# A change to a kernel

A Trainium2 kernel in raw Bass. Each change is traced through the code before it is run; then its result is given, and at the end why.

## The inputs

The reference program's inputs, by name, type and shape:

~~~text
L0_attn_x: float32 [8, 512, 128]
L0_attn_Wq: float32 [128, 128]
L0_attn_bq: float32 [128]
L0_attn_Wk: float32 [128, 128]
L0_attn_bk: float32 [128]
L0_attn_Wv: float32 [128, 128]
L0_attn_bv: float32 [128]
L0_attn_Wp: float32 [128, 128]
L0_attn_bp: float32 [128]
L0_attn_lambda_q1: float32 [8, 1, 8]
L0_attn_lambda_k1: float32 [8, 1, 8]
L0_attn_lambda_q2: float32 [8, 1, 8]
L0_attn_lambda_k2: float32 [8, 1, 8]
L0_ffn_router_weight: float32 [8, 128]
L0_ffn_ff_pre_act_weight: float32 [8, 512, 128]
L0_ffn_gate_weight: float32 [8, 512, 128]
L0_ffn_ff_post_act_weight: float32 [8, 128, 512]
L1_attn_W_K: float32 [16, 64, 128]
L1_attn_W_Q: float32 [16, 64, 128]
L1_attn_W_V: float32 [16, 64, 128]
L1_attn_W_O: float32 [128, 1024]
L1_ffn_router_w: float32 [128, 8]
L1_ffn_router_bias: float32 []
L1_ffn_gate_w: float32 [8, 128, 64]
L1_ffn_up_w: float32 [8, 128, 64]
L1_ffn_down_w: float32 [8, 64, 128]
L1_ffn_s_gate_w: float32 [128, 256]
L1_ffn_s_up_w: float32 [128, 256]
L1_ffn_s_down_w: float32 [256, 128]
~~~

## The kernel

This version passes the check below. Parts that the changes do not touch are left out, as marked.

~~~python
from collections import Counter
import numpy as np
import concourse.bass as bass
from concourse import mybir
from concourse.alu_op_type import AluOpType as ALU
F32 = mybir.dt.float32
F32R = mybir.dt.float32r
BF16 = mybir.dt.bfloat16
I32 = mybir.dt.int32
U32 = mybir.dt.uint32
ACT = mybir.ActivationFunctionType
AX = mybir.AxisListType
NB = 8
NT = 32
E = 8
# ... lines 16 to 25 left out
NG = 4 * NB
# ... lines 27 to 39 left out
        self.seen = {}
    def wait_ge(self, sem, value):
        if value > self.seen.get(sem.name, 0):
            self.e.wait_ge(sem, value)
            self.seen[sem.name] = value
class Signal:
    def __init__(self, nc, name, marks, step=1):
        self.sem = nc.alloc_semaphore(name)
        self.marks = list(marks)
        self.value = {m: step * (i + 1) for i, m in enumerate(self.marks)}
        self.no = {m: i for i, m in enumerate(self.marks)}
        self.step = step
        self.n = 0
    def inc(self, *mark):
        assert self.marks[self.n] == mark, (self.sem.name, self.marks[self.n], mark)
        self.n += 1
        return self.sem, self.step
    def at(self, *mark):
        return self.sem, self.value[mark]
class Chain:
# ... lines 60 to 62 left out
    def inc(self):
        self.n += 1
        return self.sem, 1
    def last(self):
# ... lines 67 to 71 left out
    def inc(self):
        self.n += 1
        return self.sem, 16
    def at(self, n):
        return self.sem, 16 * n
def schedule():
# ... lines 78 to 87 stand in the diff
        add("diff", b)
        yield
# ... lines 90 to 93 left out
    def route(b):
        add("ln", "r", b)
        yield
        add("apply", "r", b)
# ... lines 98 to 106 left out
        add("ahead", b)
        yield
        yield
        add("place", b)
# ... lines 111 to 113 left out
        for t in range(4):
            add("scatter", b, t)
            yield
    def table(h):
# ... lines 118 to 136 stand in the diff
            add("parts", Gr + 2)
        if b + 1 < NB:
# ... lines 139 to 162 stand in the diff
            elif at in (11, 12):
                for t in (0, 1):
                    add("scatter", p, 2 * at - 22 + t)
            elif at == 13:
                add("table", 0)
            elif at in (14, 15):
                add("weights", at - 14)
                add("rows", at - 14)
# ... lines 171 to 204 stand in the diff
        return JS if Gr + 2 < NG else (0, 1, 2, 3)
    for Gr in range(NG):
        b, g = Gr // 4, Gr % 4
        for kb in range(4):
            before = (Gr, kb - 1) if kb else (Gr - 1, 3)
            four = quarter(Gr + 2, kb) if Gr + 2 < NG else []
            for n, j in enumerate(order_of(Gr)):
                if n == 3:
                    if before[0] >= 0:
                        for i in order_of(before[0]):
                            add("pv", *before, i)
# ... lines 216 to 223 stand in the diff
                    add(*unit)
                if n >= 2:
# ... lines 226 to 231 left out
    for j in order_of(NG - 1):
        add("pv", NG - 1, 3, j)
    add("take", NG - 1)
    half = [0]
# ... lines 236 to 304 left out
        half[0] = 0
# ... lines 306 to 310 left out
        half[0] = 1
# ... lines 312 to 428 left out
def program(nc, T, out):
    order = schedule()
    def of(*kinds):
        if len(kinds) == 1:
            return [key for kind, key in order if kind == kinds[0]]
        return [(kind, *key) for kind, key in order if kind in kinds]
    PE, DVE, ACTE, POOL, SP = (Engine(e) for e in (nc.tensor, nc.vector, nc.scalar, nc.gpsimd, nc.sync))
    V, S, G, M, Q = nc.vector, nc.scalar, nc.gpsimd, nc.tensor, nc.sync
    def sb(name, shape, dt=F32):
        return nc.alloc_sbuf_tensor(name, shape, dt)
    def dram(name, shape, dt=F32):
        return nc.dram_tensor(name, shape, dt, kind="Internal").ap()
# ... lines 441 to 443 left out
    ar1r = nc.alloc_sbuf_tensor_at("ar1r", [128, 16384], F32R, offset=AR1_AT)
    x = sb("x", [128, NT, 128])
    identf = sb("identf", [128, 128])
    onesf = sb("onesf", [128, 128])
    ustrict = sb("ustrict", [128, 128])
# ... lines 449 to 453 left out
    lam = sb("lam", [8, 4, 8])
    lamw = sb("lamw", [8, 32])
    nlv = sb("nlv", [128, 1])
    warm = sb("warm", [128, 4])
    ar2 = sb("ar2", [128, 8192])
    xn = sb("xn", [128, 4, 128])
    xnT = [sb(f"xnT{i}", [128, 512]) for i in range(2)]
    ln_sets = [[sb(f"ln_{n}{i}", [128, *d]) for n, d in (("st", (4, 6)), ("mv", (4, 2)), ("ve", (4,)), ("rs", (4,)))]
# ... lines 462 to 464 left out
    misc = bank[3]
# ... lines 466 to 485 left out
    xs = [sb(f"xs{i}", [128, 4, 128]) for i in range(2)]
    xsT = sb("xsT", [128, 512])
    zrow = sb("zrow", [128, 512])
# ... lines 489 to 492 left out
    xT4 = sb("xT4", [128, 4096])
    rows_in = [dram(f"rows_in{h}", [E * LIST[h], 128]) for h in range(2)]
    rows_out = [dram(f"rows_out{h}", [ROWS[h] + 1, 128]) for h in range(2)]
# ... lines 496 to 517 stand in the diff
    wx = [t.rearrange("p (m f) -> p m f", m=3) for t in wx_at]
    xe = [ar1[:, 256 * i:256 * i + 256].rearrange("p (t d) -> p t d", d=128) for i in range(NWS)]
# ... lines 520 to 527 left out
    gat = [[ar2[:, 6656 + 256 * i + 128 * n:6784 + 256 * i + 128 * n] for n in range(2)] for i in range(NGR)]
    wqk = [res[:, :], oT[:, :]] + [att[i][:, :, :].rearrange("p t d -> p (t d)") for i in range(2)]
    zT = ar2[:, 0:4096].rearrange("p (r n) -> p r n", r=8)
    v1 = [ar1[:, 4096 * i:4096 * i + 4096].rearrange("p (k f) -> p k f", k=4) for i in range(2)]
# ... lines 532 to 551 left out
    c_pe, c_dve, c_act, c_pool = (Chain(nc, n) for n in ("own_pe", "own_dve", "own_act", "own_pool"))
    BY_ACT = ("turn", "shift", "at", "rturn", "place", "turn1", "rturn1")
    BY_DVE = ("q", "k", "v", "lam", "fin", "op", "logits", "table", "hit", "more", "tied", "heads", "op1", "down")
    misc_uses = []
    for kind, key in order:
# ... lines 557 to 562 left out
        elif kind in BY_ACT or kind in BY_DVE:
            misc_uses.append((kind, *key))
    s_full = Signal(nc, "misc_full", misc_uses)
    s_mact = Signal(nc, "misc_by_act", [m for m in misc_uses if m[0] in BY_ACT or m[0] == "turn4"
                                        or (m[0] == "v1" and m[3] == 1)])
    s_mdve = Signal(nc, "misc_by_dve", [m for m in misc_uses if m[0] in BY_DVE or (m[0] == "v1" and m[3] == 0)])
    misc_before = dict(zip(misc_uses[1:], misc_uses))
    def misc_free(*use):
        if use not in misc_before:
# ... lines 572 to 588 stand in the diff
    s_nlv = Signal(nc, "lam_exp", [("dve",)])
    s_lam = Signal(nc, "lam_act", [("act",)])
    s_sc = Signal(nc, "scores", of("scores"))
    s_mx = Signal(nc, "maxima", of("scores"))
    s_mp = Signal(nc, "max_parts", of("parts"))
# ... lines 594 to 641 left out
    a_x = [Load(nc, f"a_x{b}") for b in range(NB)]
    a_w0, a_rt, a_cst, a_w1, a_wqk, a_zr = (Load(nc, f"a_{n}") for n in ("w0", "rt", "cst", "w1", "wqk", "zr"))
    a_zq, a_st0 = Load(nc, "a_zq"), Load(nc, "a_st_first")
    a_dq, a_dk, a_dm, a_st, a_ones, a_ms, a_eo = (
# ... lines 646 to 652 left out
    def scattered(b):
        return a_sc[sc_ring(b)].at(8 if b == NB - 1 else 8 * (b // 2 + 1))
    def rows_in_of(p):
        return a_xe[p % NWS].at(sum(CH[PASSES[q][0]] // 128 for q in range(p % NWS, p + 1, NWS)))
# ... lines 657 to 664 stand in the diff
        return s_pv.at(4 * b + 3, 3, 3)
    def low_done(what, b):
# ... lines 667 to 669 left out
    def x_done(b, stage):
        if stage == "r":
            return s_mdve.at("op", b)
        if stage == "c":
            return s_comb.at(b, 3)
        return s_mdve.at("op1", b)
    def sync_program():
        def load(sem, dst, src):
            Q.dma_start(dst, src).then_inc(*sem.inc())
# ... lines 679 to 725 left out
        def shift(Gr):
# ... lines 727 to 731 left out
        def clear(b, half):
            SP.wait_ge(*s_id.at("zrow"))
            h, at = (1, 0) if b == NB - 1 else (0, 512 * b)
            rows = rows_in[h].rearrange("(e n) d -> e n d", e=E)[4 * half:4 * half + 4, at:at + 512, :]
# ... lines 736 to 749 left out
        mine = {"late": late, "q": q_rows, "k": k_rows, "shift": shift, "clear": clear,
# ... lines 751 to 756 left out
    def tensor_program():
# ... lines 758 to 763 left out
        def turn(b):
            PE.wait_ge(*s_norm.at("p", b))
            turned([xn[:, t, :] for t in range(4)], ("turn", b))
# ... lines 767 to 771 left out
        def k_rows(b):
            if b == 0:
                M.matmul(bank[0][:, :], w0[:, 1, :], xnT[0][:, :], start=True, stop=True).then_inc(*s_k0.inc(0))
                return
            PE.wait_ge(*misc_free("k", b))
            M.matmul(misc[:, :], w0[:, 1, :], xnT[b % 2][:, :], start=True, stop=True).then_inc(*s_full.inc("k", b))
        def v_rows(b):
# ... lines 779 to 784 left out
        def lam_():
            PE.wait_ge(*s_nlv.at("dve"))
            PE.wait_ge(*s_id.at("ones"))
            PE.wait_ge(*misc_free("lam"))
            M.matmul(misc[:, 0:1], onesf[0:8, :], lamw[:, 23:24], start=True, stop=True).then_inc(*s_full.inc("lam"))
        def scores(Gr, c):
            b, i, qb, a = Gr // 4, 2 * (Gr % 4) + c // 8, c % 8 // 2, c % 2
            n, rows = s_sc.no[Gr, c], slice(64 * a, 64 * a + 64)
            PE.wait_ge(*stacked(Gr))
            PE.wait_ge(*a_ones[b % 2].at(2))
            if n >= 3:
                PE.wait_ge(*s_mx.at(*s_mx.marks[n - 3]))
            M.matmul(bS[n % 3], qst[b % 2][rows, i, 128 * qb:128 * qb + 128], kst[b % 2][rows, i, :], start=True,
                     stop=True).then_inc(*s_sc.inc(Gr, c))
        def shift(Gr):
            i = Gr % 2
# ... lines 801 to 809 stand in the diff
            PE.wait_ge(*a_ones[b % 2].at(2))
            PE.wait_ge(*a_ms[Gr % 2].at(2 * (Gr // 2 + 1)))
            if n >= 3:
                PE.wait_ge(*s_ex.at(*s_ex.marks[n - 3]))
            if n == 0:
                PE.wait_ge(*s_kfree.at(0))
            M.matmul(bST[n % 3], kst[b % 2][rows, i, 128 * kb:128 * kb + 128], qst[b % 2][rows, i, :], start=True,
# ... lines 817 to 825 left out
        def fin(Gr):
            PE.wait_ge(*s_oT.at(Gr))
            turned([oT[:, 128 * t:128 * t + 128] for t in range(4)], ("fin", Gr))
        def at(b):
            PE.wait_ge(*s_diff.at(b))
            turned([att[b % 2][:, t, :] for t in range(4)], ("at", b))
        def op(b):
            PE.wait_ge(*s_mact.at("at", b))
# ... lines 834 to 838 left out
        def rturn(b):
            PE.wait_ge(*s_norm.at("r", b))
            turned([xs[b % 2][:, t, :] for t in range(4)], ("rturn", b))
        def logits(stage, b):
# ... lines 843 to 854 left out
        def place(b):
            h = int(b == NB - 1)
            ahead = rsum[:, 4 * b + h:4 * b + h + 4, :]
# ... lines 858 to 892 left out
        def outward(p):
# ... lines 894 to 899 left out
            else:
                PE.wait_ge(*s_ex.at(*s_ex.marks[-1]))
# ... lines 902 to 906 left out
        def spread(what):
            if what == "more":
                src, use = rs8[:, 68:76], ("more",)
                PE.wait_ge(*s_try.at("more"))
# ... lines 911 to 914 left out
            M.matmul(misc[:, 0:src.shape[-1]], onesf[:, :], src, start=True, stop=True).then_inc(*s_full.inc(*use))
        def tied():
            af = eq.rearrange("p e t -> p (e t)")
            PE.wait_ge(*s_tied.at("eq"))
            PE.wait_ge(*misc_free("tied"))
# ... lines 920 to 926 stand in the diff
            PE.wait_ge(*a_w1.at(7))
            lhs, rhs = xnT[b % 2][:, 128 * t:128 * t + 128], wv1[:, 512 * n:512 * n + 512]
            if b == 0 and n:
# ... lines 930 to 933 left out
                M.matmul(bank[2][:, :], lhs, rhs, start=True, stop=True).then_inc(*s_b2.inc(b, t, n))
            else:
                PE.wait_ge(*misc_free("v1", b, t, n))
                M.matmul(misc[:, :], lhs, rhs, start=True, stop=True).then_inc(*s_full.inc("v1", b, t, n))
        def heads(b, r, a):
            PE.wait_ge(*s_mact.at("turn1", b))
            PE.wait_ge(*a_wqk.at(4))
            PE.wait_ge(*misc_free("heads", b, r, a))
            k = r % 4
            M.matmul(misc[:, :], wqk[2 * a + r // 4][:, 128 * k:128 * k + 128], xnT[b % 2][:, :], start=True,
                     stop=True).then_inc(*s_full.inc("heads", b, r, a))
        def scores1(u):
            b, r, qb = UNITS[u]
            s, w, i = u % 2, 128 * (qb + 1), (8 * b + r) % 2
            if u % 4 == 0:
                PE.wait_ge(*s_mdve.at("heads", b, r, 1))
# ... lines 950 to 969 left out
        def values(pair, kb):
# ... lines 971 to 973 left out
            PE.wait_ge(*s_mdve.at("v1", b, 3, 0))
            if b:
                PE.wait_ge(*s_mact.at("v1", b, 3, 1))
# ... lines 977 to 980 left out
            for a in range(2):
                h = 2 * r + a
                w = pT4[i][:, 3 - kb, 128 * (kb + 1):640] if a else pT4[i][:, kb, 0:128 * (4 - kb)]
                ins = M.matmul(bank[2][64 * a:64 * a + 64, 128 * kb:512], v1[b % 2][:, kb, 64 * h:64 * h + 64], w,
                               start=(kb == 0), stop=(kb == 3))
            ins.then_inc(*s_v.inc(pair, kb))
        def op1(b):
            PE.wait_ge(*s_z.at(8 * b + 7, 3))
            PE.wait_ge(*misc_free("op1", b))
            for t in range(4):
                for r in range(8):
                    ins = M.matmul(misc[:, 128 * t:128 * t + 128], zT[:, r, 128 * t:128 * t + 128], wo1[:, r, :],
# ... lines 993 to 999 stand in the diff
            xt = xT4[:, 128 * t:128 * t + 128]
            PE.wait_ge(*s_mact.at("rturn1", t // 4))
# ... lines 1002 to 1005 left out
            M.matmul(pS[i][:, 0:512], xt, gw1[:, 0:512], start=True, stop=True)
            M.matmul(pS[i][:, 512:1024], xt, uw1[:, 0:512], start=True, stop=True).then_inc(*s_g.inc(t))
        def gate2(t):
# ... lines 1009 to 1015 left out
            M.matmul(bank[i][:, 256:512], xt, uw1[:, 512:768], start=True, stop=True).then_inc(*s_g2.inc(t))
# ... lines 1017 to 1039 left out
        mine = {"turn": turn, "q": q_rows, "k": k_rows, "v": v_rows, "lam": lam_, "scores": scores, "shift": shift,
# ... lines 1041 to 1048 left out
    def scalar_program():
        def turn(b):
            ACTE.wait_ge(*s_full.at("turn", b))
            if b >= 2:
                ACTE.wait_ge(*s_full.at("v", b - 2))
            S.copy(xnT[b % 2][:, :], misc[:, :]).then_inc(*s_mact.inc("turn", b))
# ... lines 1055 to 1060 left out
        def k_rows(b):
            if b == 0:
# ... lines 1063 to 1066 left out
                for a in (0, 2):
                    S.dma_start(dk[0][:, 8 * a:8 * a + 8, :], qkp[1][:, 0, :]).then_inc(*a_dk[0].inc())
                ACTE.wait_ge(*low_done("k", 0))
                S.dma_start(dk[0][:, 8:16, :], qkp[1][:, 1, :]).then_inc(*a_dk[0].inc())
# ... lines 1071 to 1073 left out
            S.activation(qkp[1][:, 0, :].bitcast(F32R), misc[:, :], ACT.Identity,
                         bias=bqk[:, 1:2]).then_inc(*s_hi.inc("k", b))
        def lam_():
            ACTE.wait_ge(*c_dve_lam)
            S.activation(lamw[:, 20:22], lamw[:, 18:20], ACT.Exp).then_inc(*s_lam.inc("act"))
# ... lines 1079 to 1087 stand in the diff
                S.dma_start(rows_out[h][ROWS[h]:ROWS[h] + 1, :], zrow[0:1, 0:128]).then_inc(*a_zr.inc())
        def shift(Gr):
            i = Gr % 2
# ... lines 1091 to 1097 stand in the diff
            S.activation(pt[n % NPT], bST[n % 3], ACT.Exp, scale=QK_SCALE).then_inc(*s_ex.inc(Gr, kb, j))
        def take(Gr):
            ACTE.wait_ge(*s_pv.at(Gr, 3, 3))
            if Gr:
                ACTE.wait_ge(*s_full.at("fin", Gr - 1))
            S.copy(oT[:, :], bO[:, :]).then_inc(*s_oT.inc(Gr))
        def at(b):
            ACTE.wait_ge(*s_full.at("at", b))
            if b:
                ACTE.wait_ge(*s_full.at("op", b - 1))
            S.copy(aT[:, :], misc[:, :]).then_inc(*s_mact.inc("at", b))
        def rturn(b):
            ACTE.wait_ge(*s_full.at("rturn", b))
            if b:
                ACTE.wait_ge(*s_full.at("logits", "r", b - 1))
            S.copy(xsT[:, :], misc[:, :]).then_inc(*s_mact.inc("rturn", b))
        def logits(stage, b):
            ACTE.wait_ge(*s_mdve.at("logits", stage, b))
            S.activation(rd[:, B4(b), :], rd[:, B4(b), :], ACT.Exp).then_inc(*s_lexp.inc(stage, b))
        def place(b):
            ACTE.wait_ge(*s_full.at("place", b))
            S.copy(flat(rpos, b), misc[:, 0:32]).then_inc(*s_mact.inc("place", b))
        def xturn(p):
# ... lines 1121 to 1124 left out
            S.copy(xeT[p % 2][:, 0:w], row_bank[:, 0:w]).then_inc(*s_xeT.inc(p))
# ... lines 1126 to 1129 left out
        def turn1(b):
# ... lines 1131 to 1174 left out
        def rturn1(b):
            ACTE.wait_ge(*s_full.at("rturn1", b))
            S.copy(xT4[:, 512 * b:512 * b + 512], misc[:, :]).then_inc(*s_mact.inc("rturn1", b))
        def gate(t):
# ... lines 1179 to 1184 left out
            S.activation(sr[i][:, 0:512], pS[i][:, 0:512], ACT.Silu).then_inc(*s_gs.inc(t))
        def gate2(t):
            i = t % 2
            ACTE.wait_ge(*s_g2.at(t))
            S.activation(sr[i][:, 512:768], bank[i][:, 0:256], ACT.Silu).then_inc(*s_gs2.inc(t))
        def turn4(t):
# ... lines 1191 to 1197 left out
            S.copy(aaT[i][:, 4:6, :],
                   misc[:, 0:256].rearrange("p (c n) -> p c n", c=2)).then_inc(*s_mact.inc("turn4", t))
        mine = {"turn": turn, "q": q_rows, "k": k_rows, "lam": lam_, "zero": zero, "consts": consts, "shift": shift,
                "exp": exp_, "take": take, "at": at, "rturn": rturn, "logits": logits, "place": place,
                "xturn": xturn, "hidden": hidden, "turn1": turn1, "v1": v1_, "warm": warm_,
                "exp1": exp1, "turnp": turnp, "values": values, "rturn1": rturn1, "gate": gate,
                "gate2": gate2, "turn4": turn4}
        for kind, key in order:
            if kind in mine:
                mine[kind](*key)
    c_dve_lam = (nc.alloc_semaphore("lam_min"), 1)
    LN_SET = {"p": 0, "c": 0, "r": 1, "d": 1}
    def vector_program():
        def after():
# ... lines 1212 to 1254 stand in the diff
            ins = V.scalar_tensor_tensor(qkp[n][:, 1, :].bitcast(F32R), src[:, :], bqk[:, n:n + 1], qkp[n][:, 0, :],
                                         ALU.add, ALU.subtract)
            ins.then_inc(*(s_kfree.inc(0) if (what, b) == ("k", 0) else s_mdve.inc(what, b)))
        def low(what, b):
            low_part(what, b, bank[0] if (what, b) == ("k", 0) else misc)
# ... lines 1260 to 1266 stand in the diff
                            bvp[:, 0, :].rearrange("p (h d) -> p h d", d=8)[:, None, :, :]
                            .broadcast_to([128, 4, 16, 8]), ALU.add).then_inc(*s_mdve.inc("v", b))
        def lam_():
            DVE.wait_ge(*a_w0.at(4))
            V.tensor_tensor(lamw[:, 0:16].rearrange("p (a d) -> p a d", a=2), lam[:, 0:4:2, :], lam[:, 1:4:2, :],
# ... lines 1272 to 1278 left out
            V.tensor_tensor(lamw[:, 22:23], lamw[:, 20:21], lamw[:, 21:22], ALU.subtract).then_inc(*c_dve.inc())
            after()
            V.tensor_scalar(lamw[:, 23:24], lamw[:, 22:23], 0.8, -1.0 / 8, ALU.add,
                            ALU.mult).then_inc(*s_nlv.inc("dve"))
            DVE.wait_ge(*s_full.at("lam"))
# ... lines 1284 to 1290 stand in the diff
            V.memset(segm[:, 0:256:NT], 0.0)
            V.memset(rsum[:, 0, :], 0.0)
# ... lines 1293 to 1301 left out
        def fin(Gr):
            b, g = Gr // 4, Gr % 4
            mvw = misc[:, :].rearrange("p (t j c) -> p t j c", t=4, j=4)
            DVE.wait_ge(*s_full.at("fin", Gr))
# ... lines 1306 to 1309 left out
            V.tensor_tensor(att[b % 2][:, :, 32 * g:32 * g + 32].rearrange("p t (j d) -> p t j d", j=4),
                            mvw[:, :, :, 0:8], rden[:, :, :, None].broadcast_to([128, 4, 4, 8]),
                            ALU.mult).then_inc(*s_mdve.inc("fin", Gr))
        def diff(b):
            i = b % 2
            DVE.wait_ge(*s_mdve.at("fin", 4 * b + 3))
            DVE.wait_ge(*s_mdve.at("lam"))
# ... lines 1317 to 1323 left out
        def logits(stage, b):
# ... lines 1325 to 1330 left out
        def likely(stage, b):
# ... lines 1332 to 1342 left out
        def top(stage, b):
            pr = rp if stage == "r" else rd
            for t in range(4 * b, 4 * b + 4):
                V.max(rsrt[:, t, :], pr[:, t, :]).then_inc(*c_dve.inc())
        def chosen(stage, b):
            B, pr, K = B4(b), (rp if stage == "r" else rd), (2 if stage == "r" else 4)
            after()
            DVE.wait_ge(*a_cst.at(1))
            last = rsrt[:, B, K - 1:K].broadcast_to([128, 4, E])
# ... lines 1352 to 1357 left out
        def place(b):
            B = B4(b)
# ... lines 1360 to 1369 left out
        def table(h):
# ... lines 1371 to 1410 left out
            def tiles(a):
# ... lines 1412 to 1472 left out
            V.tensor_reduce(cnt, eg, AX.X, ALU.add).then_inc(*s_try.inc("more"))
        def more():
            DVE.wait_ge(*s_full.at("more"))
            V.tensor_copy(hit, misc[:, 0:8]).then_inc(*s_mdve.inc("more"))
# ... lines 1477 to 1543 left out
            V.tensor_copy(v1[b % 2][:, t, 0:512], misc[:, :]).then_inc(*s_mdve.inc("v1", b, t, 0))
        def heads(b, r, a):
# ... lines 1546 to 1549 left out
            V.tensor_copy(yT[n % 2][a], misc[:, :]).then_inc(*s_mdve.inc("heads", b, r, a))
# ... lines 1551 to 1577 left out
        def weigh1(b):
            B = B4(b)
# ... lines 1580 to 1596 left out
            V.tensor_tensor(aa[i][:, 512:768], bank[i][:, 256:512], sr[i][:, 512:768],
                            ALU.mult).then_inc(*s_gm2.inc(t))
# ... lines 1599 to 1605 stand in the diff
                "more": more, "tied": tied, "keep": keep, "back": back, "share": share, "combine": combine,
                "v1": v1_, "heads": heads, "soft": soft, "norm": norm, "turnp": turnp, "op1": op1,
                "weigh1": weigh1, "gate2": gate2, "down": down}
        for kind, key in order:
            if kind in mine:
                mine[kind](*key)
    def pool_program():
        def after():
            POOL.wait_ge(*c_pool.last())
        def begin():
            G.memset(identf[:, :], 0.0).then_inc(*s_id.inc("zero_id"))
            G.memset(onesf[:, :], 1.0).then_inc(*s_id.inc("ones"))
            G.memset(mhalf[:, :], -0.5).then_inc(*s_id.inc("half"))
# ... lines 1619 to 1632 stand in the diff
            for a in range(2):
                G.dma_start(kst[i][64 * a + 32:64 * a + 34, :, :],
                            T["ones"].bitcast(F32R).rearrange("p (i n) -> p i n", i=8)).then_inc(*a_ones[i].inc())
# ... lines 1636 to 1646 stand in the diff
                            pattern=[[-1, 128]], channel_multiplier=1).then_inc(*s_id.inc("mask"))
# ... lines 1648 to 1653 stand in the diff
            POOL.wait_ge(*s_id.at("half"))
# ... lines 1655 to 1681 stand in the diff
                            ALU.add).then_inc(*s_xb.inc(b))
        def stack(b, m):
            i, part, m = b % 2, m // 8, m % 8
            a, n = m // 2 % 2, m % 2
            sem, pairs = (a_st0, slice(0, 2)) if b == 0 and part == 0 else (a_st[i], slice(0 if b else 2, 8))
# ... lines 1687 to 1693 stand in the diff
            if m < 4:
                POOL.wait_ge(*a_dq[i].at(2 * (b // 2 + 1)))
                POOL.wait_ge(*a_zq.at(2))
                dst, src, rows, of_ = qst[i], dq[i], 18 if n else 16, 0
            else:
                POOL.wait_ge(*a_dk[i].at(3 * (b // 2 + 1)))
                dst, src, rows, of_ = kst[i], dk[i], 16, 8 * n
            heads = src.bitcast(F32R).rearrange("(i a) c n -> a c i n", a=2)
            G.dma_start(dst[64 * a + 16 * n:64 * a + 16 * n + rows, pairs, :],
                        heads[a][of_:of_ + rows, pairs, :]).then_inc(*sem.inc())
        def parts(Gr):
# ... lines 1705 to 1707 left out
            if Gr >= 2:
                POOL.wait_ge(*s_full.at("shift", Gr - 2))
            G.tensor_copy(mp[i][:, :, 0:4].bitcast(F32R), mv_).then_inc(*c_pool.inc())
            after()
            G.tensor_tensor(mp[i][:, :, 4:8].bitcast(F32R), mv_, mp[i][:, :, 0:4],
                            ALU.subtract).then_inc(*s_mp.inc(Gr))
        def land(Gr):
            b, g, i = Gr // 4, Gr % 4, Gr % 2
# ... lines 1716 to 1725 stand in the diff
            G.tensor_tensor(rpx[:, B, :], rpx[:, B, :], over(r32[3], b), ALU.add).then_inc(*c_pool.inc())
            after()
            G.tensor_scalar(rpx[:, B, :], rpx[:, B, :], K + 0.5, None, ALU.is_lt).then_inc(*c_pool.inc())
            after()
            G.tensor_tensor(rq[:, B, :], rpx[:, B, :], rq[:, B, :], ALU.mult).then_inc(*c_pool.inc())
            after()
            G.tensor_tensor(rsel[:, B, :], rg[:, B, :], rq[:, B, :], ALU.add).then_inc(*s_sel.inc(stage, b))
        def ahead(b):
# ... lines 1734 to 1742 left out
        def place(b):
# ... lines 1744 to 1746 left out
            POOL.wait_ge(*s_mact.at("place", b))
# ... lines 1748 to 1751 left out
            G.tensor_tensor(rg[:, B, :], rf0[:, B, :], rd[:, B, :], ALU.mult).then_inc(*s_pick.inc(b, 0))
# ... lines 1753 to 1758 left out
        def scatter(b, t):
# ... lines 1760 to 1767 left out
        def rows(p):
# ... lines 1769 to 1814 left out
        def norm(u):
            w, c = 128 * (UNITS[u][2] + 1), 2 * (u % 4)
            POOL.wait_ge(*s_r1.at(u))
            for a in range(2):
                p = pr_[(2 * u + a) % NP][:, 0:w]
                G.tensor_scalar(p, p, rd1[:, c + a:c + a + 1], 1.0, ALU.mult, ALU.mult).then_inc(*s_p1.inc(u, a))
        def gate2(t):
            POOL.wait_ge(*s_gm.at(t))
            POOL.wait_ge(*s_w1.at(t // 4))
            av = aa[t % 2][:, 0:512].rearrange("p (e n) -> p e n", e=E)
# ... lines 1825 to 1831 stand in the diff
        for kind, key in order:
            if kind in mine:
                mine[kind](*key)
# ... lines 1835 to 1883 left out
~~~

## The check

Each version is built for the chip and then run in the instruction-level simulator with its race detector on. The run must end, and the outputs must be finite and agree with the reference within bounds. A version can fail by a data race, a semaphore race, a deadlock, NaN or inf, wrong values, a read of memory that it has not written, or a refusal by the build. The simulator fills memory that was never written with NaN and refuses most reads of bytes that still belong to an earlier tile.

## Change 1, to the kernel above

~~~diff
--- before.py
+++ after.py
@@ -78,10 +78,6 @@
     units = []
     def add(kind, *key):
         units.append((kind, key))
-    def stack(b):
-        for m in range(16 if b == 0 else 8):
-            add("stack", b, m)
-            yield
     def quarter(Gr, kb):
         return [("scores", Gr, 4 * kb + c) for c in (1, 3, 0, 2)]
     def project(b):
@@ -118,19 +114,19 @@
         add("table", h)
         yield
     def beside(b, at):
+        Gr, p = 4 * b + at // 4, b - 1
         if at % 4 == 0:
-            return [("shift", 4 * b + at // 4 + 1)]
+            return [("shift", Gr + 1)] if Gr + 1 < NG else []
         if at % 4 == 1:
-            return [("fin", 4 * b + at // 4 - 1)]
+            return [("fin", Gr - 1)] if Gr else []
+        units = {2: ("at", p), 3: ("op", p), 6: ("v", b + 1), 7: ("rturn", p), 10: ("turn", b + 2),
+                 11: ("logits", "r", p), 14: ("q", b + 2), 15: ("k", b + 2)}
         if b == NB - 1:
-            return {2: [("at", b - 1)], 3: [("op", b - 1)], 6: [("rturn", b - 1)], 7: [("logits", "r", b - 1)],
-                    10: [("place", b - 1)]}.get(at, [])
-        units = {2: [("at", b - 1)], 3: [("op", b - 1)], 6: [("v", b + 1)], 7: [("turn", b + 2)],
-                 10: [("rturn", b - 1)], 11: [("logits", "r", b - 1)], 14: [("q", b + 2)], 15: [("k", b + 2)]}
-        return [u for u in units.get(at, []) if 0 <= u[-1] < NB and u != ("v", 1)]
+            units = {2: ("at", p), 3: ("op", p), 6: ("rturn", p), 7: ("logits", "r", p), 10: ("place", p)}
+        u = units.get(at)
+        return [u] if u and 0 <= u[-1] < NB and u != ("v", 1) else []
     def behind(b, at):
-        Gr, p = 4 * b + at // 4, b - 1
-        last = b == NB - 1
+        Gr, p, last = 4 * b + at // 4, b - 1, b == NB - 1
         if at % 4 == 1 and Gr + 1 < NG:
             add("land", Gr + 1)
         if at % 4 == 3 and Gr + 2 < NG:
@@ -139,24 +135,33 @@
             for m, when in enumerate((0, 1, 2, 2, 3, 3, 4, 5)):
                 if when == at:
                     add("stack", b + 1, m)
-        if b + 2 < NB:
-            for when, unit in ((4, ("ln", "p", b + 2)), (5, ("apply", "p", b + 2)), (14, ("low", "q", b + 2)),
-                               (15, ("low", "k", b + 2))):
-                if when == at:
-                    add(*unit)
-        if at in (9, 13):
-            add("clear", b, at // 4 - 2)
         if b > 0:
             if at == 1:
                 add("diff", p)
-            for when, units in ((4 if last else 7, [("ln", "r", p)]), (5 if last else 8, [("apply", "r", p)]),
-                                (8 if last else 12, [("likely", "r", p), ("top", "r", p)]),
-                                (9 if last else 13, [("chosen", "r", p), ("ahead", p)])):
-                if when == at:
-                    for unit in units:
-                        add(*unit)
+            if at in (3, 4):
+                add("ln2", "r", p, at - 3)
+            if at in (5, 6) if not last else at == 5:
+                for half in (0, 1) if last else (at - 5,):
+                    add("apply2", "r", p, half)
+            if at == (8 if last else 12):
+                add("likely", "r", p)
+                add("top", "r", p)
+            if at == (9 if last else 13):
+                add("chosen", "r", p)
+                add("ahead", p)
             if at == 15 and not last:
                 add("place", p)
+        if b + 2 < NB:
+            if at in (7, 8):
+                add("ln2", "p", b + 2, at - 7)
+            if at in (8, 9):
+                add("apply2", "p", b + 2, at - 8)
+            if at == 13:
+                add("bias_x", b + 2)
+            if at in (14, 15):
+                add("low", "qk"[at - 14], b + 2)
+        if at in (9, 13):
+            add("clear", b, at // 4 - 2)
         if last:
             if at == 10:
                 add("rows_at", p)
@@ -171,34 +176,32 @@
         if b > 1:
             if at == 0:
                 add("rows_at", b - 2)
-            elif 4 <= at < 8:
-                add("scatter", b - 2, at - 4)
+            if at in (4, 6, 8, 10):
+                add("scatter", b - 2, at // 2 - 2)
     add("zero", 0)
-    for unit in (("ln", "p", 0), ("apply", "p", 0), ("ln", "p", 1), ("turn", 0), ("apply", "p", 1), ("q", 0),
-                 ("low", "q", 0), ("k", 0), ("low", "k", 0), ("turn", 1)):
+    for unit in (("ln", "p", 0), ("ones_of_v",), ("apply", "p", 0), ("ln", "p", 1), ("turn", 0), ("apply", "p", 1),
+                 ("q", 0), ("low", "q", 0), ("k", 0), ("low", "k", 0), ("turn", 1)):
         add(*unit)
     for m in range(8):
         add("stack", 0, m)
-    add("zero", 1)
+    add("v", 0)
+    add("q", 1)
     for m in range(8, 16):
         add("stack", 0, m)
+    add("low", "q", 1)
     add("consts")
-    for kb in range(4):
-        for unit in quarter(0, kb):
+    for n, more in enumerate(([("k", 1)], [("low", "k", 1)], [("v", 1), ("zero", 1)], [])):
+        for unit in quarter(0, n) + more:
             add(*unit)
-        if kb < 2:
-            add("qk"[kb], 1)
-            add("low", "qk"[kb], 1)
     add("parts", 0)
     add("shift", 0)
     add("land", 0)
-    add("zero", 2)
+    for b in range(2):
+        add("bias_x", b)
     add("ones", 1)
-    for kb in range(4):
-        for unit in quarter(1, kb):
+    for n in range(4):
+        for unit in quarter(1, n):
             add(*unit)
-        if kb < 2:
-            add("v", kb)
     add("lam")
     add("parts", 1)
     def order_of(Gr):
@@ -216,8 +219,7 @@
                     if kb == 0 and Gr > 0:
                         add("take", Gr - 1)
                     for unit in beside(b, 4 * g + kb):
-                        if unit != ("fin", -1) and unit != ("shift", NG):
-                            add(*unit)
+                        add(*unit)
                 if n < 2:
                     add("exp", Gr, kb, j)
                 for unit in four[n:n + 1]:
@@ -496,22 +498,22 @@
     ab = ar1r[:, :].rearrange("p (r s i n) -> p r s i n", r=2, s=2, i=8)
     qst = [ab[:, i, 0] for i in range(2)]
     kst = [ab[:, i, 1] for i in range(2)]
-    def zero_rows(a):
-        return ar1r[64 * a + 32:64 * a + 64, 0:8192].bitcast(F32)
+    def zero_rows(i, a):
+        return ar1r[64 * a + 32:64 * a + 64, 8192 * i:8192 * i + 8192].bitcast(F32)
     vst = [ar2[:, 2048 * i:2048 * i + 2048].rearrange("p (k h c) -> p k h c", k=4, h=16) for i in range(2)]
     pt = [ar2[:, 4096 + 512 * i:4096 + 512 * i + 512] for i in range(NPT)]
     qkp = [xT4[:, 1024 * i:1024 * i + 1024].rearrange("p (a n) -> p a n", a=2) for i in range(2)]
     res = sb("res", [128, 512])
     mx = [sb(f"mx{i}", [128, 16]) for i in range(2)]
     mp = [sb(f"mp{i}", [128, 4, 8]) for i in range(2)]
-    mT = [xT4[0:8, 2048 + 512 * i:2560 + 512 * i] for i in range(2)]
+    mT = [xT4[0:32, 2048 + 128 * i:2176 + 128 * i] for i in range(2)]
     oT = sb("oT", [128, 512])
     rden = sb("rden", [128, 4, 4])
     att = [sb(f"att{i}", [128, 4, 128]) for i in range(2)]
     aT = sb("aT", [128, 512])
     dq = [dram(f"dq{i}", [16, 18, 512]) for i in range(2)]
     dk = [dram(f"dk{i}", [16, 24, 512]) for i in range(2)]
-    dm = [dram(f"dm{i}", [8, 512]) for i in range(2)]
+    dm = [dram(f"dm{i}", [32, 128]) for i in range(2)]
     bST = [bank[0][:, :], bank[1][:, :], pS[0][:, 0:512]]
     bS, bO = [pS[0][:, 512:1024], pS[1][:, 0:512], pS[1][:, 512:1024]], bank[2]
     wx_at = [ar1[:, 5632:7168], ar2[:, 0:1536], ar2[:, 2048:3584], ar2[:, 3584:5120]]
@@ -572,17 +574,18 @@
             return s_full.sem, 0
         was = misc_before[use]
         return (s_mact if was in s_mact.value else s_mdve).at(*was)
-    s_id = Signal(nc, "consts", [(n,) for n in ("zero_id", "ones", "half", "identf", "zrow", "v0z",
-                                                "v0", "v1z", "v1", "mask0", "mask", "ustrict", "warm")])
+    s_id = Signal(nc, "consts", [(n,) for n in ("zero_id", "ones", "half", "identf", "zrow", "mask0",
+                                                "mask", "ustrict", "warm")])
+    s_v1s = Signal(nc, "ones_of_v", [(0,), (1,)])
     s_seg = Signal(nc, "segments", [("seg",)])
     s_zd = Signal(nc, "zero_rows_by_dve", [(0,)])
-    s_zp = Signal(nc, "zero_rows_by_pool", [(0,)])
-    s_za = Signal(nc, "zero_rows_by_act", [(0,), (1,)])
-    s_var = Signal(nc, "variance", of("ln"))
-    s_rstd = Signal(nc, "rstd", of("ln"))
-    s_norm = Signal(nc, "normed", [k for k in of("apply") if k[0] in "pr"])
-    s_norm1 = Signal(nc, "normed1", [k for k in of("apply") if k[0] in "cd"])
-    s_xb = Signal(nc, "x_plus_bias", of("turn"))
+    s_zp = Signal(nc, "zero_rows_by_pool", [(0,), (1,)])
+    s_za = Signal(nc, "zero_rows_by_act", [(0,)])
+    lns = [k[1:3] for k in of("ln", "ln2") if k[0] == "ln" or k[3] == 1]
+    s_var = Signal(nc, "variance", lns)
+    s_rstd = Signal(nc, "rstd", lns)
+    s_norm = Signal(nc, "normed", [k[1:3] for k in of("apply", "apply2") if k[0] == "apply" or k[3] == 1])
+    s_xb = Signal(nc, "x_plus_bias", of("bias_x"))
     s_hi = Signal(nc, "qk_high", of("q", "k"))
     s_k0 = Signal(nc, "k_first", [(0,)])
     s_kfree = Signal(nc, "k_first_read", [(0,)])
@@ -657,8 +660,6 @@
     def stacked(Gr):
         b = Gr // 4
         return a_st0.at(8) if Gr == 0 else a_st[b % 2].at(8 * (b // 2 + 1))
-    def normed(stage, b):
-        return (s_norm if stage in "pr" else s_norm1).at(stage, b)
     def st_done(b):
         return s_st.at(4 * b + 3, 3, 3)
     def pv_done(b):
@@ -801,9 +802,8 @@
             PE.wait_ge(*s_mp.at(Gr))
             PE.wait_ge(*misc_free("shift", Gr))
             PE.wait_ge(*s_id.at("identf"))
-            for q in range(4):
-                ins = M.transpose(misc[0:8, 128 * q:128 * q + 128], mp[i][:, q, :], identf[:, :])
-            ins.then_inc(*s_full.inc("shift", Gr))
+            M.transpose(misc[0:32, 0:128], mp[i][:, :, :].rearrange("p q c -> p (q c)"),
+                        identf[:, :]).then_inc(*s_full.inc("shift", Gr))
         def exp_(Gr, kb, j):
             b, i, a = Gr // 4, 2 * (Gr % 4) + j // 2, j % 2
             n, rows = s_st.no[Gr, kb, j], slice(64 * a, 64 * a + 64)
@@ -920,7 +920,7 @@
             M.matmul(misc[:, 0:256], ustrict[:, :], af, start=True, stop=True)
             M.matmul(misc[:, 256:512], onesf[:, :], af, start=True, stop=True).then_inc(*s_full.inc("tied"))
         def turn1(b):
-            PE.wait_ge(*s_norm1.at("c", b))
+            PE.wait_ge(*s_norm.at("c", b))
             turned([xn[:, t, :] for t in range(4)], ("turn1", b))
         def v1_(b, t, n):
             PE.wait_ge(*s_mact.at("turn1", b))
@@ -993,7 +993,7 @@
                                    start=(r == 0), stop=(r == 7))
             ins.then_inc(*s_full.inc("op1", b))
         def rturn1(b):
-            PE.wait_ge(*s_norm1.at("d", b))
+            PE.wait_ge(*s_norm.at("d", b))
             turned([xs[0][:, t, :] for t in range(4)], ("rturn1", b))
         def gate(t):
             i = t % 2
@@ -1079,9 +1079,8 @@
         def zero(i):
             if i:
                 ACTE.wait_ge(*s_id.at("zrow"))
-                rows = slice(64 * i - 32, 64 * i)
-                S.copy(ar1r[rows, 8192:16384].rearrange("p (m n) -> p m n", n=512),
-                       zrow[rows, None, :].broadcast_to([32, 16, 512])).then_inc(*s_za.inc(i - 1))
+                S.copy(ar1r[32:64, 8192:16384].rearrange("p (m n) -> p m n", n=512),
+                       zrow[32:64, None, :].broadcast_to([32, 16, 512])).then_inc(*s_za.inc(0))
         def consts():
             ACTE.wait_ge(*s_id.at("zrow"))
             for h in range(2):
@@ -1091,7 +1090,7 @@
             ACTE.wait_ge(*s_full.at("shift", Gr))
             if Gr >= 2:
                 ACTE.wait_ge(*a_dm[i].at(Gr // 2))
-            S.copy(mT[i], misc[0:8, :]).then_inc(*s_mact.inc("shift", Gr))
+            S.copy(mT[i], misc[0:32, 0:128]).then_inc(*s_mact.inc("shift", Gr))
         def exp_(Gr, kb, j):
             n = s_st.no[Gr, kb, j]
             ACTE.wait_ge(*s_st.at(Gr, kb, j))
@@ -1212,43 +1211,63 @@
             DVE.wait_ge(*c_dve.last())
         ln_before = {}
         for sets in ("pc", "rd"):
-            those = [k for k in of("ln") if k[0] in sets]
+            those = [k for k in lns if k[0] in sets]
             ln_before.update(zip(those[1:], those))
-        def ln(stage, b):
+        def ln_tiles(stage, b, tiles):
             stt, mv = ln_sets[LN_SET[stage]][0:2]
             was = ln_before.get((stage, b))
             if was:
                 DVE.wait_ge(*s_var.at(*was))
+                DVE.wait_ge(*s_norm.at(*was))
             if stage == "p":
                 DVE.wait_ge(*a_x[b].at(1))
             else:
                 DVE.wait_ge(*x_done(b, stage))
-            for t in range(4):
+            for t in tiles:
                 V.bn_stats(stt[:, t, :], x[:, 4 * b + t, :]).then_inc(*c_dve.inc())
             after()
-            if was:
-                DVE.wait_ge(*normed(*was))
-            for t in range(4):
+            for t in tiles:
                 ins = V.bn_aggr(mv[:, t, :], stt[:, t, :])
-            ins.then_inc(*s_var.inc(stage, b))
+            if t == 3:
+                ins.then_inc(*s_var.inc(stage, b))
+        def ln(stage, b):
+            ln_tiles(stage, b, range(4))
+        def ln2(stage, b, half):
+            ln_tiles(stage, b, range(2 * half, 2 * half + 2))
         APPLIED = {("p", b): ("turn", b) for b in range(NB)} | {("c", b): ("turn1", b) for b in range(NB)}
-        xn_users = [APPLIED[k] for k in of("apply") if k in APPLIED]
-        def apply(stage, b):
-            if stage in "pr":
-                return
+        xn_users = [APPLIED[k] for k in s_norm.marks if k in APPLIED]
+        def apply_tiles(stage, b, tiles):
             mv, rstd = ln_sets[LN_SET[stage]][1], ln_sets[LN_SET[stage]][3]
             DVE.wait_ge(*s_rstd.at(stage, b))
-            dst = xn if stage == "c" else xs[0]
-            if stage == "c":
-                DVE.wait_ge(*s_full.at(*(("turn1", b - 1) if b else ("turn", NB - 1))))
-            elif b:
-                DVE.wait_ge(*s_full.at("rturn1", b - 1))
-            else:
-                DVE.wait_ge(*scattered(NB - 2))
-            for t in range(4):
+            if stage in "pc":
+                dst = xn
+                n = xn_users.index(APPLIED[stage, b])
+                if n:
+                    DVE.wait_ge(*s_full.at(*xn_users[n - 1]))
+            elif stage == "r":
+                dst = xs[b % 2]
+                if b >= 2:
+                    DVE.wait_ge(*scattered(b - 2))
+            else:
+                dst = xs[0]
+                if b:
+                    DVE.wait_ge(*s_full.at("rturn1", b - 1))
+                else:
+                    DVE.wait_ge(*scattered(NB - 2))
+            for t in tiles:
                 ins = V.tensor_scalar(dst[:, t, :], x[:, 4 * b + t, :], mv[:, t, 0:1], rstd[:, t:t + 1],
                                       ALU.subtract, ALU.mult)
-            ins.then_inc(*s_norm1.inc(stage, b))
+            if t == 3:
+                ins.then_inc(*s_norm.inc(stage, b))
+        def apply(stage, b):
+            apply_tiles(stage, b, range(4))
+        def apply2(stage, b, half):
+            apply_tiles(stage, b, range(2 * half, 2 * half + 2))
+        def ones_of_v():
+            for i in range(2):
+                V.memset(ar2[:, 2048 * i:2048 * i + 2048], 0.0).then_inc(*c_dve.inc())
+                after()
+                V.memset(vst[i][:, :, :, 8:9], 1.0).then_inc(*s_v1s.inc(i))
         def low_part(what, b, src):
             n = "qk".index(what)
             DVE.wait_ge(*s_hi.at(what, b))
@@ -1260,7 +1279,7 @@
         def v_rows(b):
             i = b % 2
             DVE.wait_ge(*s_full.at("v", b))
-            DVE.wait_ge(*s_id.at(f"v{i}"))
+            DVE.wait_ge(*s_v1s.at(i))
             if b >= 2:
                 DVE.wait_ge(*pv_done(b - 2))
             V.tensor_tensor(vst[i][:, :, :, 0:8], misc[:, :].rearrange("p (t h d) -> p t h d", t=4, h=16),
@@ -1284,7 +1303,7 @@
             V.tensor_copy(nlv[:, :], misc[:, 0:1]).then_inc(*s_mdve.inc("lam"))
         def zero(i):
             if i == 0:
-                V.memset(zero_rows(0), 0.0).then_inc(*s_zd.inc(0))
+                V.memset(zero_rows(0, 0), 0.0).then_inc(*s_zd.inc(0))
         def consts():
             V.memset(segm[:, :], 1.0).then_inc(*c_dve.inc())
             after()
@@ -1599,7 +1618,8 @@
         def down(t):
             DVE.wait_ge(*s_full.at("down", t))
             V.tensor_tensor(x[:, t, :], misc[:, 256:384], x[:, t, :], ALU.add).then_inc(*s_mdve.inc("down", t))
-        mine = {"ln": ln, "apply": apply, "low": low, "v": v_rows, "lam": lam_, "zero": zero, "consts": consts,
+        mine = {"ln": ln, "ln2": ln2, "apply": apply, "apply2": apply2, "ones_of_v": ones_of_v, "low": low,
+                "v": v_rows, "lam": lam_, "zero": zero, "consts": consts,
                 "scores": scores, "fin": fin, "diff": diff, "op": op, "logits": logits, "likely": likely,
                 "bias": bias, "top": top, "chosen": chosen, "place": place, "rows_at": rows_at, "table": table,
                 "hidden": hidden, "outward": outward, "weigh": weigh, "try": try_, "hit": hit_, "over": over_,
@@ -1619,14 +1639,10 @@
             POOL.wait_ge(*s_id.at("zero_id"))
             G.affine_select(out=identf[:, :], in_=identf[:, :], compare_op=ALU.not_equal, fill=1.0, base=0,
                             pattern=[[-1, 128]], channel_multiplier=1).then_inc(*s_id.inc("identf"))
-        def ones_of_v():
-            for i in range(2):
-                G.memset(ar2[:, 2048 * i:2048 * i + 2048], 0.0).then_inc(*s_id.inc(f"v{i}z"))
-                POOL.wait_ge(*s_id.at(f"v{i}z"))
-                G.memset(vst[i][:, :, :, 8:9], 1.0).then_inc(*s_id.inc(f"v{i}"))
         def ones(i):
             if i:
-                POOL.wait_ge(*s_za.at(1))
+                POOL.wait_ge(*s_za.at(0))
+                POOL.wait_ge(*s_zp.at(1))
             else:
                 POOL.wait_ge(*s_zd.at(0))
                 POOL.wait_ge(*s_zp.at(0))
@@ -1636,11 +1652,10 @@
         def zero(i):
             if i == 0:
                 POOL.wait_ge(*s_id.at("identf"))
-                G.memset(zero_rows(1), 0.0).then_inc(*s_zp.inc(0))
+                G.memset(zero_rows(0, 1), 0.0).then_inc(*s_zp.inc(0))
                 ones(0)
                 G.memset(zrow[:, :], 0.0).then_inc(*s_id.inc("zrow"))
         def consts():
-            ones_of_v()
             G.memset(maskf[:, :], 0.0).then_inc(*s_id.inc("mask0"))
             POOL.wait_ge(*s_id.at("mask0"))
             G.affine_select(out=maskf[:, 384:512], in_=maskf[:, 384:512], compare_op=ALU.is_ge, fill=NEG, base=0,
@@ -1648,6 +1663,9 @@
             G.affine_select(out=ustrict[:, :], in_=onesf[:, :], compare_op=ALU.is_gt, fill=0.0, base=0,
                             pattern=[[1, 128]], channel_multiplier=-1).then_inc(*s_id.inc("ustrict"))
             G.memset(warm[:, :], 0.0).then_inc(*s_id.inc("warm"))
+            POOL.wait_ge(*s_id.at("warm"))
+            G.memset(zero_rows(1, 1), 0.0).then_inc(*s_zp.inc(1))
+            POOL.wait_ge(*s_zp.at(1))
         def ln(stage, b):
             mv, ve, rstd = ln_sets[LN_SET[stage]][1:4]
             POOL.wait_ge(*s_var.at(stage, b))
@@ -1655,27 +1673,10 @@
             G.tensor_scalar(ve[:, :], mv[:, :, 1], LN_EPS, None, ALU.add).then_inc(*c_pool.inc())
             after()
             G.tensor_tensor(rstd[:, :], ve[:, :], mhalf[:, 0:4], ALU.pow).then_inc(*s_rstd.inc(stage, b))
-        def apply(stage, b):
-            if stage in "cd":
-                return
-            mv, rstd = ln_sets[LN_SET[stage]][1], ln_sets[LN_SET[stage]][3]
-            POOL.wait_ge(*s_rstd.at(stage, b))
-            if stage == "p":
-                dst = xn
-                if b:
-                    POOL.wait_ge(*s_full.at("turn", b - 1))
-                else:
-                    POOL.wait_ge(*a_x[0].at(1))
-            else:
-                dst = xs[b % 2]
-                POOL.wait_ge(*x_done(b, "r"))
-                if b >= 2:
-                    POOL.wait_ge(*scattered(b - 2))
-            for t in range(4):
-                ins = G.tensor_scalar(dst[:, t, :], x[:, 4 * b + t, :], mv[:, t, 0:1], rstd[:, t:t + 1],
-                                      ALU.subtract, ALU.mult)
-            ins.then_inc(*s_norm.inc(stage, b))
-        def turn(b):
+        def ln2(stage, b, half):
+            if half:
+                ln(stage, b)
+        def bias_x(b):
             POOL.wait_ge(*s_norm.at("p", b))
             POOL.wait_ge(*a_w0.at(4))
             G.tensor_tensor(x[:, B4(b), :], x[:, B4(b), :], bvp[:, 1, :][:, None, :].broadcast_to([128, 4, 128]),
@@ -1687,7 +1688,8 @@
             if b >= 2:
                 POOL.wait_ge(*st_done(b - 2))
             elif b == 1:
-                POOL.wait_ge(*s_za.at(1))
+                POOL.wait_ge(*s_za.at(0))
+                POOL.wait_ge(*s_zp.at(1))
             else:
                 POOL.wait_ge(*s_zd.at(0))
                 POOL.wait_ge(*s_zp.at(0))
@@ -1716,10 +1718,10 @@
             POOL.wait_ge(*a_dm[i].at(Gr // 2 + 1))
             if b >= 2:
                 POOL.wait_ge(*st_done(b - 2))
-            heads = dm[i].bitcast(F32R).rearrange("(c i a) n -> a c i n", c=2, a=2)
+            heads = dm[i].bitcast(F32R).rearrange("(q c i a) n -> a c i q n", q=4, c=2, a=2)
             for a in range(2):
-                G.dma_start(qst[b % 2][64 * a + 32:64 * a + 34, 2 * g:2 * g + 2, :],
-                            heads[a]).then_inc(*a_ms[i].inc())
+                G.dma_start(qst[b % 2][64 * a + 32:64 * a + 34, 2 * g:2 * g + 2, :]
+                            .rearrange("c i (q n) -> c i q n", q=4), heads[a]).then_inc(*a_ms[i].inc())
         def chosen(stage, b):
             B, K = B4(b), (2 if stage == "r" else 4)
             POOL.wait_ge(*s_eq.at(stage, b))
@@ -1825,7 +1827,7 @@
             G.tensor_tensor(av, av, rw[:, t, :][:, :, None].broadcast_to([128, E, 64]),
                             ALU.mult).then_inc(*s_aw.inc(t))
         begin()
-        mine = {"ln": ln, "apply": apply, "turn": turn, "zero": zero, "consts": consts, "ones": ones, "stack": stack, "parts": parts,
+        mine = {"ln": ln, "ln2": ln2, "bias_x": bias_x, "zero": zero, "consts": consts, "ones": ones, "stack": stack, "parts": parts,
                 "land": land, "chosen": chosen, "ahead": ahead,
                 "place": place, "rows_at": rows_at, "scatter": scatter, "rows": rows, "weights": weights,
                 "fetch": fetch, "norm": norm, "gate2": gate2}
~~~

### Trace

1. Hunks in order.
 - `schedule`: the `stack` generator goes and `beside` is rewritten. `behind` uses `ln2`, `apply2` and `bias_x`, and spreads `scatter` over at = 4, 6, 8, 10. The prologue is reordered.
 - Views: `zero_rows(i, a)`; `mT` becomes 32x128 in `xT4`; `dm` becomes [32, 128].
 - Signals: `s_id` loses the v marks and `s_v1s` appears. `s_za` has one mark, `s_zp` two. `s_norm1` merges into `s_norm`, and `s_xb` follows `bias_x`.
 - PE: one transpose into `misc[0:32, 0:128]`; `turn1` and `rturn1` wait on `s_norm`.
 - ACT: one zero copy; a 32-row `mT` copy.
 - DVE: all applies, split LN, and `ones_of_v`.
 - Pool: `zero_rows(1, 1)` memset, `bias_x`, new `land` patterns.

2. Signal marks. For ("apply2","r",0,1), `k[1:3]` is ("r",0). The half-0 key is dropped by `k[3] == 1`, and a plain "apply" key short-circuits before `k[3]`. DVE increments only at `t == 3`, so `inc` meets the marks in queue order. For `ln2`, `s_rstd` is incremented by Pool only when `half` is 1, on the same `lns` list. `s_id` on Pool runs zero_id, ones, half, identf, zrow, mask0, mask, ustrict, warm, which equals the new list. `s_v1s.inc(0)`, `inc(1)` and `s_zp.inc(0)`, `inc(1)` match as well.

3. Does the first LN reuse deadlock on DVE? `ln("p",1)` now waits `s_norm.at("p",0)` before `bn_stats`. The order is ln p0, ones_of_v, apply p0, ln p1, so the increment is earlier in the queue. For b = 0 in the loop, ln2 p2 comes at 7 and 8, apply2 at 8 and 9. At 8, `ln2(...,1)` is added before `apply2(...,0)`, which waits for the Pool rstd of that same unit. Closed. For c and d, the previous apply was already waited for on DVE within `ln`, so moving that wait earlier in the same function adds no new queue dependency.

4. Is `mv` or `stt` overwritten while read? Half 0 touches tiles 0 and 1, half 1 tiles 2 and 3. The next user waits on `s_var` and `s_norm` of `was`. `s_norm` came after `s_rstd`, hence after Pool's read of `mv`. VectorE's queue is strict FIFO, but the Trainium skill warns that a same-engine read needs a wait; `after()` supplies it between stats and aggregation, and `s_rstd` covers `mv` for the apply.

5. x and xn hazards. `apply_tiles` for p waits `s_full` of the preceding turn through `xn_users`. ln2 r at 3 waits `s_mdve.at("op", p)`. Could `op` at 3 come later in DVE order? `diff` at 1 waits for the fin placed in `beside` at 1, and `diff` is in `behind`; the working order therefore puts `beside` ahead, and `op` precedes. `bias_x(b)` on Pool waits `s_norm.at("p", b)`, so all four tile reads are done. bias_x 2 lands in block 0 at 13, op 2 in block 3. The op body that waits on `s_xb` is left out.

6. `xs` reuse. apply2 r p, for p = 6 in the last block at 5, writes `xs[0]` and waits `scattered(4)`. scatter 4 was queued in block 6 at 4..10. For p = 2 in block 3, scatter 0 was queued in block 2. The PE read in `rturn` precedes logits, place and then scatter, so the scatter count covers it too. In block 7, scatter 5 ends at 10 and scatter 6 starts at 11.

7. misc order in the prologue: turn 0, q 0, turn 1, v 0, q 1, k 1, v 1, shift 0, lam. DVE order is low q0, low k0, v0, low q1, four maxima, low k1, four maxima, v1. PE q 1 waits for v0's DVE copy; k 1 waits for low q1, which is earlier than any maxima. PE issues four scores, k 1, four scores, v 1; the maxima waits reach back only to n-3. No cycle appears. `xnT[0]` is overwritten by turn 2 (block 0, at 10), which waits `s_full.at("v", 0)`. q1 and k1 read `xnT[1]`, written by turn 1.

8. `vst` initialisation. DVE clears 2048 columns (4*16*32), waits `after()`, sets column 8, and `v_rows` waits `s_v1s.at(i)`. That wait precedes `s_mdve.inc("v", b)`, so a PE reader held on v sees ones and zeros. The early memsets have no earlier user in the printed lines.

9. Zero rows, i = 1. ACT writes partitions 32:64, columns 8192:16384 (16*512). Pool writes 96:128, the same columns. `ones(1)` and `stack(1, m)` wait on both `s_za.at(0)` and `s_zp.at(1)`. Pool's memset is in `consts`, and ACT's copy in zero 1, ahead of `ones(1)`; ACT waits only for zrow there. Start partitions 32 and 96 are quadrant starts. The PE reads wait on `a_ones[1]`.

10. Maxima layout. `mp` is [128, 4, 8], so "p (q c)" is 32 adjacent columns; the transpose gives row 8q + c', column n. 32 rows by 128 fp32 take 512 bytes of the misc bank. `mT` sits at columns 2048..2303 of `xT4`, past `qkp` (0..2047). `dm` row q, c, i, a: before, c' was (c i a) and the column 128q + n; now "(q c i a) n -> a c i q n" puts the same value at c, i, 128q + n. With q = 3, c = 1, i = 0, a = 1 the row is 24+4+0+1 = 29, as `mp[:, 3, 5]` demands. SP's store to `dm` is left out; both sides are 32x128.

11. Is the `land` DMA legal? Source dims are [2, 2, 4, 128] with strides 512, 256, 1024, 1; the destination is partition, 512, 128, 1. Partitions step only in dim 0, and the last dim is contiguous. The source cannot merge below four dims. The Trainium skill does not say that a four-dim copy is refused. This is the one operand whose acceptance is not shown.

12. Waits lost with removed blocks. Pool's apply waited on `a_x[0]`, `x_done` and `scattered`; DVE holds the first two through ln and the third in `apply_tiles`. Users of `s_norm1` are replaced in every printed place. The local `half` in `behind` shadows nothing used there.

13. Weighing. No fault follows from the printed lines. The riskiest new access is `land`'s four-dim source, whose values match by step 10. The reordered prologue is closed by `misc_free` and the `s_v1s` wait. A pass is forecast, with a build refusal of the DMA pattern or an unseen wait as the remaining risk.

Verdict before the run: it passes the check (chance of passing: 72 in 100).

### Result

The version passed the check. It also gave the right result on a Trainium2 chip.

## Why change 1 passed

A near version failed with a data race:

~~~text
RaceCondition: Serialization hazard (Pool instruction with Q7 core 0 writing SBUF partitions 96-111 then Pool instruction with Q7 core 6 writing SBUF partitions 96-111): the earlier instruction is Pool instruction #38 and engine Pool is only synchronized with Pool instructions through #37 when the current instruction issues; two Q7 cores both reading, or both writing, the same 16 SBUF partitions at the same time can corrupt data and hang the Pool engine (seen on trn2 hardware). Make the Pool engine wait for the earlier instruction's completion before it issues the current one.
Earlier instruction:
[cut]
~~~

From that version to this one:

~~~diff
--- before.py
+++ after.py
@@ -1666,4 +1666,5 @@
             POOL.wait_ge(*s_id.at("warm"))
             G.memset(zero_rows(1, 1), 0.0).then_inc(*s_zp.inc(1))
+            POOL.wait_ge(*s_zp.at(1))
         def ln(stage, b):
             mv, ve, rstd = ln_sets[LN_SET[stage]][1:4]
~~~

The easiest place to break is the new Pool memset of `zero_rows(1, 1)`. Its operand starts at partition 96, so Q7 core 0 serves 96-111 there. In an instruction that starts at partition 0, core 6 serves them.

`consts` orders both sides. `POOL.wait_ge(*s_id.at("warm"))` stands between the full-height `warm` memset and this one. The added `POOL.wait_ge(*s_zp.at(1))` makes Pool wait for completion before going on.

The near version differs only by lacking that second wait. Its message has core 0 writing 96-111, then core 6 writing 96-111, with Pool synchronised only through #37. The earlier instruction #38 is likely this memset. The later one is likely the `mp` copy in `parts(0)`, the next Pool compute in the printed prologue. The `s_zp.at(1)` wait in `ones(1)` comes later in the schedule.

The rule that decides comes from the message: two Q7 cores must not both write the same 16 partitions at once. The Trainium skill's GPSIMD reference agrees that consecutive Pool instructions are no barrier between cores.

The trace in hindsight. The forecast was right, but no step tested the deciding hazard. Step 9 checks the later DMA writes and PE reads of the zero rows and omits Pool's own next instruction and the wait after the memset.
Step 7 is false in "four scores, k 1, four scores, v 1": eight scores lie between `k 1` and `v 1`. It is also false in "four maxima, low k1": eight maxima precede `low k1`. No cycle follows from either.
Step 11 is false in "The source cannot merge below four dims": c has stride 512, i stride 256 and count 2, so they merge to stride 256, count 4, leaving three. The pass settles that the build accepts the `land` pattern.
Step 5's order of `beside` before `behind` rested on left-out lines, as did the `op` body and SP's `dm` store.

To carry over. When a change adds a Pool compute instruction whose operand starts at a partition other than 0, check for a completion wait or an explicit drain between it and each other Pool instruction that reaches the same 16 partitions from another start where both read, or both write, them, even when they share no bytes.
